# A change to a kernel

A Trainium2 kernel in raw Bass. Each change is traced through the code before it is run; then its result is given, and at the end why.

## The inputs

From the reference program:

~~~python
kernel_name = 'mk_prb_d1_jaxref_r2_24aaca'
_drawn_inputs = setup_inputs
def setup_inputs(seed: int=0):
    np.random.seed(seed)
    _w = jnp.asarray
    def _L0_attn_setup():
        import jax, jax.numpy as jnp
        import numpy as np
        EMB = 512
        HEADS = 16
        HEAD_DIM = EMB // HEADS
        key = jax.random.key(seed)
        ks = jax.random.split(key, 5)
        B, N = (2, 1024)
        x = jax.random.normal(ks[0], (B, N, EMB), dtype=jnp.float32)
        lim_qkv = 1.0 / np.sqrt(EMB)
        qkv_w = jax.random.uniform(ks[1], (3 * EMB, EMB), minval=-lim_qkv, maxval=lim_qkv, dtype=jnp.float32)
        qkv_b = jax.random.uniform(ks[2], (3 * EMB,), minval=-lim_qkv, maxval=lim_qkv, dtype=jnp.float32)
        proj_w = jax.random.uniform(ks[3], (EMB, EMB), minval=-lim_qkv, maxval=lim_qkv, dtype=jnp.float32)
        proj_b = jax.random.uniform(ks[4], (EMB,), minval=-lim_qkv, maxval=lim_qkv, dtype=jnp.float32)
        return {'x': x, 'qkv_w': qkv_w, 'qkv_b': qkv_b, 'proj_w': proj_w, 'proj_b': proj_b}
    _L0_attn_in = _L0_attn_setup()
    def _L0_ffn_setup():
        import jax, jax.numpy as jnp
        import numpy as np
        TOP_K = 2
        key = jax.random.key(seed)
        ks = jax.random.split(key, 6)
        B, S, D, E = (8, 2048, 512, 8)
        s = 1.0 / np.sqrt(D)
        return {'x': jax.random.normal(ks[0], (B, S, D), dtype=jnp.float32), 'Wr': jax.random.normal(ks[1], (D, E), dtype=jnp.float32) * s, 'br': jnp.zeros((E,), dtype=jnp.float32), 'W1': jax.random.normal(ks[2], (E, D, D), dtype=jnp.float32) * s, 'b1': jnp.zeros((E, D), dtype=jnp.float32), 'W2': jax.random.normal(ks[3], (E, D, D), dtype=jnp.float32) * s, 'b2': jnp.zeros((E, D), dtype=jnp.float32)}
    _L0_ffn_in = _L0_ffn_setup()
    _d = {'L0_attn_x': _L0_attn_in['x'], 'L0_attn_qkv_w': _L0_attn_in['qkv_w'], 'L0_attn_qkv_b': _L0_attn_in['qkv_b'], 'L0_attn_proj_w': _L0_attn_in['proj_w'], 'L0_attn_proj_b': _L0_attn_in['proj_b'], 'L0_ffn_Wr': _L0_ffn_in['Wr'], 'L0_ffn_br': _L0_ffn_in['br'], 'L0_ffn_W1': _L0_ffn_in['W1'], 'L0_ffn_b1': _L0_ffn_in['b1'], 'L0_ffn_W2': _L0_ffn_in['W2'], 'L0_ffn_b2': _L0_ffn_in['b2']}
    _x0 = _d['L0_attn_x']
    _d['L0_attn_x'] = jax.random.normal(jax.random.fold_in(jax.random.key(seed), 1), (4, 2048, 512), dtype=_x0.dtype)
    del _x0
    return _d
def setup_inputs(seed=0):
    import zlib
    import numpy as np
    out = dict(_drawn_inputs(seed))
    spreads = {'L0_ffn_br': (0.0, 0.1), 'L0_ffn_b1': (0.0, 0.1), 'L0_ffn_b2': (0.0, 0.1)}
    factors = {'L0_attn_qkv_w': 3.531, 'L0_attn_qkv_b': 4.175, 'L0_attn_proj_b': 3.037}
    for name, (base, spread) in spreads.items():
        noise = np.random.default_rng([zlib.crc32(name.encode()), seed]).standard_normal(out[name].shape)
        drawn = base * np.exp(spread * noise) if base else spread * noise
        out[name] = jnp.asarray(drawn.astype(out[name].dtype))
    for name, factor in factors.items():
        out[name] = (out[name] * factor).astype(out[name].dtype)
    return out
~~~

## The kernel

This version passes the check below. Parts that the changes do not touch are left out, as marked.

~~~python
import concourse.bass as bass
from concourse import mybir
from contextlib import ExitStack
F32 = mybir.dt.float32
F32R = mybir.dt.float32r
U32 = mybir.dt.uint32
ALU = mybir.AluOpType
ACT = mybir.ActivationFunctionType
AX = mybir.AxisListType
P = 128
B, N, C = 4, 2048, 512
H, D = 16, 32
E = 8
EPS = 1e-5
SCALE = float(D) ** -0.5
CC = C // P
TOK = 512
NCH = N // TOK
TT = TOK // P
HQ = H // 4
NQ = B * HQ
KT = N // P
def since(base, count):
    return max(base + count, 0) if isinstance(base, int) else base + count
def dense_stage(nc, x, x0, wqkvT, qk_bT, v_b, wr, br, w1, b1T, w2, b2, proj_b, qh_d, ql_d, kh_d, kl_d, v_d, y_d):
    NW = 3 * C
    WP = 2 * C
    ORDER = ["qk"] * 8 + ["v"] * 4 + ["h", "h", "t"] * 4
    PER = {k: ORDER.count(k) for k in ("qk", "v", "h", "t")}
    ctx = ExitStack()
    with ctx:
        def sb(name, shape, dt):
            return ctx.enter_context(nc.sbuf_tensor(name, shape, dt))
        def sem(name):
            return ctx.enter_context(nc.semaphore(name))
# ... lines 36 to 72 left out
        rot = [ctx.enter_context(nc.psum_tensor(f"rot{i}", [P, 512], F32)) for i in range(4)]
        acc = [ctx.enter_context(nc.psum_tensor(f"acc{i}", [P, 512], F32)) for i in range(TT)]
# ... lines 75 to 94 left out
        NPRE = CC * NW // WP
        NEXP = 2 * 2 * CC * C // WP
# ... lines 97 to 110 left out
        def used_hidden(b, i, j):
            if j == 1:
                return o_ready, b * NCH * TT + i * TT
            return h_used, since(b * NCH * 7, i * 7 + max(j - 1, 0))
        def bank_of_t(n):
            return n if n < TT else (8 + 4 + 3 * (n % TT) + 2) % 4
        def bank_of_h(j):
            return (8 + 4 + 3 * (j // 2) + j % 2) % 4
# ... lines 119 to 144 left out
                def picked(b):
                    return [sp.value_load(top_row[0:1, bass.ds(b * E + e, 1)], min_val=0, max_val=E - 1) for e in range(2)]
# ... lines 147 to 154 left out
                def turn(b, last):
                    pick = picked(b)
                    sp.wait_ge(gelu_done, b * NCH * PER["h"])
                    for e in range(2):
                        sp.dma_start(b1_sb[:, e, :], b1T[bass.ds(pick[e], 1), :, :].rearrange("a p c -> (a p) c")).then_inc(b1_ld, 16)
                    sp.wait_ge(y_added, b * NCH * TT)
                    for e in range(2):
                        sp.dma_start(x_res[:, e, :], b2[bass.ds(pick[e], 1), :].rearrange("a n -> (a n)").partition_broadcast(P)).then_inc(res_ld[e], 16)
                    for i in range(NCH):
                        tok = b * N + i * TOK
                        for m in range(8):
                            hi_d, lo_d = ((qh_d, ql_d), (kh_d, kl_d))[m // 4]
                            dst = slice(i * TOK, (i + 1) * TOK)
                            sp.wait_ge(qk_lo_done, b * NCH * 8 + i * 8 + m + 1)
                            sp.dma_start(hi_d[bass.ds(b * HQ + m % 4, 1), :, dst].rearrange("a p n -> (a p) n"),
                                         qk_hi[:, m % 2, :].bitcast(F32)).then_inc(qk_st[m % 2], 16)
                            sp.dma_start(lo_d[bass.ds(b * HQ + m % 4, 1), :, dst].rearrange("a p n -> (a p) n"),
                                         qk_lo[:, m % 2, :].bitcast(F32)).then_inc(qk_st[m % 2], 16)
                            if i == 0 and m < NEXP - 2:
                                load_piece(b, pick, m + 2)
                        for t in range(TT):
                            sp.wait_ge(v_done, b * NCH * TT + i * TT + t + 1)
                            sp.dma_start(v_d[bass.ds(b * HQ, HQ), :, i * TT + t, :].rearrange("q p d -> p q d"),
                                         v_out[:, t % 2, :].rearrange("p (q d) -> p q d", d=P)).then_inc(v_st[t % 2], 16)
                        if i == NCH - 1 and not last:
                            next_pick = picked(b + 1)
                            load_piece(b + 1, next_pick, 0)
                            load_piece(b + 1, next_pick, 1)
                        if not (last and i >= NCH - 2):
                            for t in range(TT):
                                sp.wait_ge(ready["t"], b * NCH * TT + i * TT + TT + t + 1)
                                sp.dma_start(xt[:, t, :], x[bass.ds(tok + 2 * TOK + t * P, P), :]).then_inc(x_ld[t], 16)
                        for t in range(TT):
                            if i == 0 and t < 2:
                                sp.wait_ge(bias_half, b + 1)
                            else:
                                sp.wait_ge(y_added, b * NCH * TT + i * TT + t - 1)
                            sp.dma_start(x_res[:, t % 2, :], x[bass.ds(tok + t * P, P), :]).then_inc(res_ld[t % 2], 16)
                            if t >= 2:
                                sp.wait_ge(y_done, b * NCH * TT + i * TT + t - 1)
                                sp.dma_start(y_d[bass.ds(tok + (t - 2) * P, P), :], y_out[:, t % 2, :]).then_inc(y_st[t % 2], 16)
                        for t in range(TT - 2, TT):
                            sp.wait_ge(y_done, b * NCH * TT + i * TT + t + 1)
                            sp.dma_start(y_d[bass.ds(tok + t * P, P), :], y_out[:, t % 2, :]).then_inc(y_st[t % 2], 16)
# ... lines 199 to 212 left out
                def inverse_deviation(rows, cols, count):
                    pool.wait_ge(var_ready, count)
                    pool.tensor_tensor(rstd[0:rows, 0:cols], var_eps[0:rows, 0:cols], minus_half[0:rows, 0:cols],
                                       ALU.pow).then_inc(rstd_done, 1)
# ... lines 217 to 220 left out
                def turn(b, last):
                    for i in range(NCH):
                        if not (last and i == NCH - 1):
                            inverse_deviation(P, TT, b * NCH + i + 3)
                        for j in range(8):
                            n = i * 8 + j
                            pool.wait_ge(h_hi_done, b * NCH * 8 + n + 1)
                            pool.wait_ge(*used_hidden(b, i, j))
                            pool.tensor_tensor(h_lo[:, n % 2, :], h_f[:, n % 2, :], h_hi[:, n % 2, :].bitcast(F32),
                                               ALU.subtract).then_inc(h_lo_done, 1)
                        for t in range(TT):
                            n = i * TT + t
                            if n == 0:
                                pool.wait_ge(bias_done, b + 1)
                            pool.wait_ge(y_added, b * NCH * TT + n + 1)
                            pool.tensor_tensor(y_out[:, t % 2, :], y_out[:, t % 2, :], y_bias[:, :], ALU.add).then_inc(y_done, 1)
# ... lines 237 to 242 left out
                def transposed_hi(b, n, s, t):
                    act.wait_ge(ready["t"], b * NCH * TT + n + 1)
                    act.activation(xnT_hi[:, s, :, t * P:(t + 1) * P],
                                   rot[bank_of_t(n)][:, :].rearrange("p (c n) -> p c n", n=P), ACT.Copy).then_inc(t_hi, 1)
                def dmas(k):
                    return 2 if (k * WP) % NW + WP > NW else 1
# ... lines 249 to 254 left out
                def turn(b, last):
                    for i in range(NCH):
                        for m in range(8):
                            n = i * 8 + m
                            act.wait_ge(ready["qk"], b * NCH * 8 + n + 1)
                            if n == 0:
                                act.wait_ge(const_ld, 80)
                            act.wait_ge(qk_st[m % 2], since(b * NCH * 4 * 32, (n // 2) * 32))
                            act.activation(qk_hi[:, m % 2, :], rot[m % 4][:, :], ACT.Identity,
                                           bias=qk_bias[:, m:m + 1]).then_inc(qk_hi_done, 1)
                            if i == 0:
                                before = dmas(1) + dmas(NPRE - 1) if m % 2 else dmas(0)
                                act.wait_ge(stage_ld[m % 2], 16 * before + 16 * (NEXP // 2 * b + m // 2 + 1))
                                act.wait_ge(o_ready, b * NCH * TT)
                                act.activation(we_flat[0][:, m * WP:(m + 1) * WP], stage[:, m % 2, :], ACT.Copy,
                                               scale=0.5 if m // 2 % 2 else 1.0).then_inc(w_hi_done, 1)
                        for j in range(8):
                            n = i * 8 + j
                            if n == 0:
                                act.wait_ge(b1_ld, b * 32 + 32)
                            act.wait_ge(ready["h"], b * NCH * 8 + n + 1)
                            act.wait_ge(h_lo_done, since(b * NCH * 8, n - 1))
                            act.activation(h_f[:, j % 2, :], rot[bank_of_h(j)][:, :], ACT.Gelu,
                                           bias=b1_sb[:, j // 4, j % 4:j % 4 + 1]).then_inc(gelu_done, 1)
                            if j % 2 and not (last and i == NCH - 1):
                                transposed_hi(b, i * TT + TT + j // 2, (i + 1) % 2, j // 2)
# ... lines 281 to 312 left out
                def norm_combine(b, n):
                    combine(P, TT, b * NCH * 9 + n * 9 + 6 + TT, b * NCH + n + 2)
# ... lines 315 to 344 left out
                def turn(b, last):
                    for i in range(NCH):
                        for m in range(8):
                            n = i * 8 + m
                            dve.wait_ge(qk_hi_done, b * NCH * 8 + n + 1)
                            dve.wait_ge(qk_st[m % 2], since(b * NCH * 4 * 32, (n // 2) * 32))
                            dve.scalar_tensor_tensor(out=qk_lo[:, m % 2, :], in0=rot[m % 4][:, :], scalar=qk_bias[:, m:m + 1],
                                                     in1=qk_hi[:, m % 2, :].bitcast(F32), op0=ALU.add,
                                                     op1=ALU.subtract).then_inc(qk_lo_done, 1)
                            if i == 0:
                                dve.wait_ge(w_hi_done, NEXP * b + NPRE + m + 1)
                                dve.scalar_tensor_tensor(out=we_flat[1][:, m * WP:(m + 1) * WP], in0=stage[:, m % 2, :],
                                                         scalar=0.5 if m // 2 % 2 else 1.0,
                                                         in1=we_flat[0][:, m * WP:(m + 1) * WP].bitcast(F32),
                                                         op0=ALU.mult, op1=ALU.subtract).then_inc(w_lo_done, 1)
                            if not (last and i == NCH - 1):
                                if 1 <= m < 5:
                                    norm_stats(b, i + 1, m - 1)
                                elif m == 5:
                                    norm_combine(b, i + 1)
                                elif m >= 6:
                                    norm_apply(b, i + 1, 2 * (m - 6))
                                    norm_apply(b, i + 1, 2 * (m - 6) + 1)
                        for t in range(TT):
                            n = i * TT + t
                            dve.wait_ge(ready["v"], b * NCH * TT + n + 1)
                            dve.wait_ge(v_st[t % 2], since(b * NCH * TT // 2 * 16, (n // 2) * 16))
                            dve.tensor_tensor(v_out[:, t % 2, :], rot[t % 4][:, :], v_bias[:, :], ALU.add).then_inc(v_done, 1)
                        if i == 0:
                            for e in range(2):
                                dve.wait_ge(res_ld[e], b * (NCH * TT // 2 + 1) * 16 + 16)
                            dve.wait_ge(y_done, b * NCH * TT)
                            dve.tensor_tensor(y_bias[:, :], x_res[:, 0, :], x_res[:, 1, :], ALU.add).then_inc(bias_half, 1)
                            dve.wait_ge(bias_half, b + 1)
                            dve.scalar_tensor_tensor(out=y_bias[:, :], in0=y_bias[:, :], scalar=0.5, in1=p_bias[:, :],
                                                     op0=ALU.mult, op1=ALU.add).then_inc(bias_done, 1)
                        for j in range(8):
                            n = i * 8 + j
                            dve.wait_ge(gelu_done, b * NCH * 8 + n + 1)
                            dve.wait_ge(*used_hidden(b, i, j))
                            dve.tensor_copy(h_hi[:, j % 2, :], h_f[:, j % 2, :]).then_inc(h_hi_done, 1)
                            if j % 2 and not (last and i == NCH - 1):
                                transposed_lo(b, i * TT + TT + j // 2, (i + 1) % 2, j // 2)
                        for t in range(TT):
                            n = i * TT + t
                            dve.wait_ge(o_ready, b * NCH * TT + n + 1)
                            dve.wait_ge(res_ld[t % 2], b * (NCH * TT // 2 + 1) * 16 + (n // 2 + 2) * 16)
                            dve.wait_ge(y_st[t % 2], since(b * NCH * TT // 2 * 16, (n // 2) * 16))
                            dve.tensor_tensor(y_out[:, t % 2, :], acc[t][:, :], x_res[:, t % 2, :], ALU.add).then_inc(y_added, 1)
                turn(0, False)
                with dve.Fori(1, B - 1) as b:
                    turn(b, False)
                turn(B - 1, True)
            @block.tensor
            def _(pe):
                pe.wait_ge(ident_ok, 1)
                pe.wait_ge(x0_norm, 1)
                for c in range(CC):
                    last_op = pe.transpose(rot[0][:, c * B:(c + 1) * B], x0_sb[:, c * P:(c + 1) * P], ident[0:B, 0:B])
                last_op.then_inc(x0_tr, 1)
                pe.wait_ge(x0_sbd, 1)
                def transpose_tile(b, n, t):
                    pe.wait_ge(ln_done, b * NCH * TT + n + 1)
                    for c in range(CC):
                        op = pe.transpose(rot[bank_of_t(n)][:, c * P:(c + 1) * P], xt[:, t, c * P:(c + 1) * P], ident[:, :])
                    op.then_inc(ready["t"], 1)
                def split_product(out, pairs, start, stop):
                    for k, ((lh, ll), (rh, rl)) in enumerate(pairs):
                        pe.matmul(out, lh, rh, start=start and k == 0, stop=False)
                        pe.matmul(out, lh, rl, start=False, stop=False)
                        op = pe.matmul(out, ll, rh, start=False, stop=stop and k == len(pairs) - 1)
                    return op
                for t in range(TT):
                    transpose_tile(0, t, t)
                pe.wait_ge(const_ld, 80)
                for c in range(CC):
                    last_op = pe.matmul(acc[0][0:B, 0:E], x0T[:, c, :], wr_sb[:, c, :], start=(c == 0), stop=(c == CC - 1))
                last_op.then_inc(x0_sc, 1)
                pe.wait_ge(x0_step, 1)
                def turn(b, last):
                    for i in range(NCH):
                        s = i % 2
                        pe.wait_ge(t_hi, b * NCH * TT + (i + 1) * TT)
                        pe.wait_ge(t_lo, b * NCH * TT + (i + 1) * TT)
                        if i == 0:
                            pe.wait_ge(w_lo_done, b * NEXP + NPRE)
                        u = 0
                        for m in range(8):
                            if m > 0:
                                pe.wait_ge(*used_bank(b, i, u, last))
                            cols = slice(m * P, (m + 1) * P)
                            split_product(rot[u % 4][:, :], [((wq_hi[:, c, cols], wq_lo[:, c, cols]), (xnT_hi[:, s, c, :], xnT_lo[:, s, c, :]))
                                                             for c in range(CC)], True, True).then_inc(ready["qk"], 1)
                            u += 1
                        for t in range(TT):
                            pe.wait_ge(*used_bank(b, i, u, last))
                            rows = slice(t * P, (t + 1) * P)
                            split_product(rot[u % 4][:, :], [((xnT_hi[:, s, c, rows], xnT_lo[:, s, c, rows]), (wq_hi[:, c, 2 * C:], wq_lo[:, c, 2 * C:]))
                                                             for c in range(CC)], True, True).then_inc(ready["v"], 1)
                            u += 1
                        for j in range(9):
                            if j < 8:
                                if i == 0:
                                    pe.wait_ge(w_lo_done, b * NEXP + NPRE + (j // 4 + 1) * 4)
                                pe.wait_ge(*used_bank(b, i, u, last))
                                e, cols = j // 4, slice(j % 4 * P, (j % 4 + 1) * P)
                                split_product(rot[u % 4][:, :], [((we_hi[:, e, 0, c, cols], we_lo[:, e, 0, c, cols]), (xnT_hi[:, s, c, :], xnT_lo[:, s, c, :]))
                                                                 for c in range(CC)], True, True).then_inc(ready["h"], 1)
                                u += 1
                            if j % 2 and j < 8:
                                if not (last and i == NCH - 1):
                                    pe.wait_ge(*used_bank(b, i, u, last))
                                    transpose_tile(b, i * TT + TT + j // 2, j // 2)
                                u += 1
                            if j > 0:
                                k = j - 1
                                pe.wait_ge(h_hi_done, b * NCH * 8 + i * 8 + k + 1)
                                pe.wait_ge(h_lo_done, b * NCH * 8 + i * 8 + k + 1)
                                for t in range(TT):
                                    if k == 0:
                                        pe.wait_ge(y_added, since(b * NCH * TT, i * TT + t + 1 - TT))
                                    rows = slice(t * P, (t + 1) * P)
                                    op = split_product(acc[t][:, :], [((h_hi[:, k % 2, rows], h_lo[:, k % 2, rows]),
                                                                       (we_hi[:, k // 4, 1, k % 4, :], we_lo[:, k // 4, 1, k % 4, :]))],
                                                       k == 0, k == 7)
                                    if k == 7:
                                        op.then_inc(o_ready, 1)
                                if k < 7:
                                    op.then_inc(h_used, 1)
                turn(0, False)
                with pe.Fori(1, B - 1) as b:
                    turn(b, False)
                turn(B - 1, True)
def attention_stage(nc, qh_d, ql_d, kh_d, kl_d, v_d, inv_d, o_d):
    R = 3 * D
    QC = N // TOK
    UN = 4 * TT * (N // 512)
    NP = KT // 2
    QR = 4 * TOK // P
    SLOTS = 7
    AHEAD = 6
    SB = 3
    RING = 4
    def pair_slots(group):
        a, b, c, d = 0, 1, 2, 3
        for _ in range(group):
            a, b, c, d = c, b, d, a
        return a, b, c, d
    NA, NJ = NP + 1, 4
    PARTS = [(2, 0, False, 7), (4, 0, True, 10), (0, NA, False, 11)]
    NS = len(PARTS)
    ctx = ExitStack()
    with ctx:
        def sb(name, shape, dt):
            return ctx.enter_context(nc.sbuf_tensor(name, shape, dt))
        def sem(name):
            return ctx.enter_context(nc.semaphore(name))
        k_x = [sb(f"k_x{i}", [R + 1, 4, N], F32R) for i in range(2)]
        q_x = [sb(f"q_x{i}", [R + 1, 4, TOK], F32R) for i in range(QC)]
        v_sb = [sb(f"v_sb{i}", [P, KT, P], F32) for i in range(2)]
        p_sb = sb("p_sb", [P, SLOTS, 4, TOK], F32)
        p_pair = sb("p_pair", [P, 4, 4, TOK], F32)
        ones = sb("ones", [P, D], F32)
        ident = sb("ident_b", [P, P], F32)
        unit_max = sb("unit_max", [P, 4 * TT, N // 512], F32)
        row_max = sb("row_max", [P, 4 * TT], F32)
        shift = sb("shift", [4 * TT, P], F32R)
        o_raw = sb("o_raw", [P, TOK], F32)
        sum_raw = sb("sum_raw", [P, TOK], F32)
        o_inv = sb("o_inv", [P, TOK], F32)
        sum_t = sb("sum_t", [P, QR], F32)
        inv_t = sb("inv_t", [P, QR], F32)
        st_ps = [ctx.enter_context(nc.psum_tensor(f"st_ps{i}", [P, TOK], F32)) for i in range(SB)]
        mx_ps = [ctx.enter_context(nc.psum_tensor(f"mx_ps{i}", [P, 512], F32)) for i in range(RING)]
        o_ps = ctx.enter_context(nc.psum_tensor("o_ps", [P, TOK], F32))
        k_ld = [sem(f"k_ld{i}") for i in range(2)]
        head_ld = [sem(f"head_ld{i}") for i in range(4)]
        q_ld = [sem(f"q_ld{i}") for i in range(QC)]
        v_ld = [sem(f"v_ld{i}") for i in range(2)]
        shift_ld, o_st = sem("shift_ld"), sem("o_st")
        zeroed, ident_ok, ones_ok = sem("zeroed_b"), sem("ident_ok_b"), sem("ones_ok")
        st_ready, unit_ready, rows_ready = sem("st_ready"), sem("unit_ready"), sem("rows_ready")
        pv_done, sum_done = sem("pv_done"), sem("sum_done")
        exp_done, o_copied, shift_done = sem("exp_done"), sem("o_copied"), sem("shift_done")
        bank_read, max_done, inv_done, o_done = sem("bank_read"), sem("max_done"), sem("inv_done"), sem("o_done")
        pair_done, joined = sem("pair_done"), sem("joined")
        sum_ld, inv_st, inv_ld = sem("sum_ld"), sem("inv_st"), sem("inv_ld")
        G = 2 * QC
        TURNS = NQ // 2
        SK = 4 * KT
        STEPS = ["USUSUSUVUSSUSUSUS", "USUSUSUVUSSUSUSUS", "USUSUSUVZUSSUSUSUS", "USUSUSUVZUSSUSUSUS",
                 "USUSUSUVUSSUSUSUS", "USUSUSUVUSSUSUSUS", "USUSUSUVTUSSUSUSUS", "USUSUSUVZUSSUSUSUS"]
        FIRST = sum(s.count("U") for s in STEPS[AHEAD:])
        PARTS_AT = [at for _, _, _, at in PARTS]
        FILLS = [(j, i, step) for j in range(NP) for i, step in enumerate(STEPS[j]) if step in "UTZ"]
        PLACE = {(j, i): p for p, (j, i, _) in enumerate(FILLS)}
        PLACES = -(-len(FILLS) // RING) * RING
        TURNED = [p for p, (_, _, step) in enumerate(FILLS) if step == "T"][0]
        UNIT_PLACE = [p for p, (j, _, step) in enumerate(FILLS) if step == "U" and j >= AHEAD]
        UNIT_PLACE += [p for p, (j, _, step) in enumerate(FILLS) if step == "U" and j < AHEAD]
        def filled(step, j, g, first, last):
            if step == "U":
                return not (last and g + (2 if j >= AHEAD else 1) >= G) and (g > -2 or j >= AHEAD)
            return step == "Z" and not (first and (g < 0 or g == 0 and j + NP in PARTS_AT))
        def reads(g, place, first, last):
            if place < 0:
                return reads(g - 1, place + PLACES, first, last)
            if g < 0 and not first:
                return -sum(step != "T" for _, _, step in FILLS[place + 1:])
            return sum(filled(step, j, n, first, last) for n in range(-2 if first else 0, g + 1)
                       for p, (j, _, step) in enumerate(FILLS) if n < g or p <= place)
        READS = sum(step != "T" for _, _, step in FILLS)
        FIRST_READS = reads(G - 1, PLACES, True, False)
        def read_count(L, g, place, first, last):
            n = reads(g, place, first, last)
            return n if first else (L * G + g + 1) * READS + (n + FIRST_READS - (G + g + 1) * READS)
        PARTS_IN = sum(at < NP for at in PARTS_AT)
        LAST_PART = PARTS_AT[-1]
        PART_PLACE = {at: PLACE[at % NP, STEPS[at % NP].index("Z")] for at in PARTS_AT}
        PARTS_BY = {at: n + 1 for n, at in enumerate(PARTS_AT)}
        ALL_READS = read_count(TURNS - 1, G - 1, PLACES, False, True)
        def part_before(at):
            if at == PARTS_AT[0]:
                return 0
            old = PARTS_AT[PARTS_AT.index(at) - 1]
            return PART_PLACE[old] - (PLACES if at >= NP > old else 0)
        def unit_at(j, i):
            steps = "".join(STEPS[AHEAD if j >= AHEAD else 0:j]) + STEPS[j][:i]
            return steps.count("U") + (0 if j >= AHEAD else FIRST)
        def units_of(j):
            return [unit_at(j, i) for i, step in enumerate(STEPS[j]) if step == "U"]
        def bank(g, m):
            return (g * SK + m) % SB
        def score_read(g, m):
            if m >= SB or g > 0:
                return g * SK + m - SB + 1
            return [n for n in range(-SB, 0) if bank(G, n) == bank(0, m)][0] + 1
        assert units_of(AHEAD - 1)[-1] == UN - 1 and "".join(STEPS).count("U") == UN and TURNED >= RING
        assert all(step.count("S") == 8 for step in STEPS)
        with nc.Block() as block:
            @block.sync
            def _(sp):
                def load_keys(it, u, heads):
                    for part, src in enumerate((kh_d, kh_d, kl_d)):
                        sp.dma_start(k_x[u][part * D:(part + 1) * D, heads, :].bitcast(F32),
                                     src[it, heads.start * D:heads.stop * D, :].rearrange("(h d) n -> d h n", d=D)).then_inc(k_ld[u], 16)
                def load_values(it, u):
                    sp.dma_start(v_sb[u][:, :, :], v_d[it, :, :, :]).then_inc(v_ld[u], 16)
                def load_queries(it, qc):
                    for part, src in enumerate((qh_d, ql_d, qh_d)):
                        sp.dma_start(q_x[qc][part * D:(part + 1) * D, :, :].bitcast(F32),
                                     src[it, :, qc * TOK:(qc + 1) * TOK].rearrange("(h d) n -> d h n", d=D)).then_inc(q_ld[qc], 16)
                def load_shift(count, qc):
                    sp.wait_ge(shift_done, count)
                    sp.dma_start(q_x[qc][R:R + 1, :, :].bitcast(F32),
                                 shift[:, :].bitcast(F32)).then_inc(shift_ld, 16)
                def spread_sums(read):
                    sp.wait_ge(bank_read, read)
                    sp.dma_start(sum_t[:, :], sum_raw[0:P:D, :]).then_inc(sum_ld, 16)
                def spread_inverse(count):
                    sp.wait_ge(inv_done, count)
                    sp.dma_start(inv_d.rearrange("h (r n) -> (h r) n", n=QR), inv_t[:, :]).then_inc(inv_st, 16)
                    sp.wait_ge(inv_st, count * 16)
                    if not (isinstance(count, int) and count == 1):
                        sp.wait_ge(o_st, (count - 1) * 16)
                    for h in range(4):
                        sp.dma_start(o_inv[h * D:(h + 1) * D, :], inv_d[h, :].partition_broadcast(D)).then_inc(inv_ld, 16)
                def store_group(turn0, it, qc, count):
                    dst = o_d[it, :, qc * TOK:(qc + 1) * TOK]
                    sp.lower_val(dst.offset * 4)
                    sp.wait_ge(o_done, count)
                    sp.dma_start(dst, o_inv[:, :]).then_inc(o_st, 16)
                load_queries(0, 0)
                for h in range(4):
                    for part, src in enumerate((kh_d, kh_d, kl_d)):
                        sp.dma_start(k_x[0][part * D:(part + 1) * D, h, :].bitcast(F32), src[0, h * D:(h + 1) * D, :]).then_inc(head_ld[h], 16)
                for qc in range(1, QC):
                    load_queries(0, qc)
                load_values(0, 0)
                load_shift(1, 0)
                def turn(L, first, last):
                    for g in range(G):
                        u, qc = g // QC, g % QC
                        it, more = L * 2 + u, not (last and u == 1)
                        if qc == 0 and more:
                            sp.wait_ge(pv_done, L * G * KT + g * KT)
                            load_keys(it + 1, 1 - u, slice(0, 2))
                        if qc > 0 and more:
                            sp.wait_ge(st_ready, L * G * SK + g * SK)
                            if qc < 3:
                                load_keys(it + 1, 1 - u, slice(qc + 1, qc + 2))
                            else:
                                load_values(it + 1, 1 - u)
                            load_queries(it + 1, qc - 1)
                        if qc == 0 and not (first and u == 0):
                            sp.wait_ge(st_ready, L * G * SK + g * SK)
                            load_queries(it, QC - 1)
                        if not (first and g == 0):
                            spread_sums(read_count(L, g, PART_PLACE[LAST_PART], first, last))
                        if not (last and g == G - 1):
                            load_shift(L * G + g + 2, (qc + 1) % QC)
                        if not (first and g == 0):
                            spread_inverse(L * G + g)
                            store_group(L, it - 1 if qc == 0 else it, (qc - 1) % QC, L * G + g)
# ... lines 649 to 651 left out
                turn(TURNS - 1, False, True)
                spread_sums(ALL_READS + len(PARTS_AT) - PARTS_IN)
                spread_inverse(NQ * QC)
                store_group(0, NQ - 1, QC - 1, NQ * QC)
# ... lines 656 to 668 left out
                def normalise(count):
                    pool.wait_ge(inv_ld, count * 64)
                    pool.wait_ge(o_copied, count)
                    pool.tensor_tensor(o_inv[:, :], o_raw[:, :], o_inv[:, :], ALU.mult).then_inc(o_done, 1)
# ... lines 673 to 677 left out
                def join(into, slot):
                    pool.dma_start(p_pair[:, into, :, :], p_pair[:, slot, :, :], accum_op=ALU.add).then_inc(joined, 16)
# ... lines 680 to 716 left out
            def _(act):
                def turn_shift(count):
                    act.wait_ge(rows_ready, count)
                    if not (isinstance(count, int) and count == 1):
                        act.wait_ge(shift_ld, (count - 1) * 16)
                    act.activation(shift[:, :], mx_ps[TURNED % RING][0:4 * TT, 0:P], ACT.Copy, scale=-1.0).then_inc(shift_done, 1)
                def copy_o(count):
                    act.wait_ge(pv_done, count * KT)
# ... lines 725 to 727 left out
                def turn(L, first, last):
                    for g in range(G):
                        for kt in range(KT):
                            n = g * KT + kt
                            for h in range(4):
                                m = 4 * kt + h
                                if m == 3 and not (first and g == 0):
                                    copy_o(L * G + g)
                                if m == 8 * AHEAD + 3 and not (last and g == G - 1):
                                    turn_shift(L * G + g + 2)
                                act.wait_ge(st_ready, L * G * SK + 4 * n + h + 1)
                                if h == 0:
                                    act.wait_ge(pv_done, since(L * G * KT, n - SLOTS + 1))
                                    old = n - SLOTS
                                    act.wait_ge(pair_done, since(L * G * NA, old // KT * NA + old % KT // 2 + 1))
                                act.activation(p_sb[:, (L * G * KT + n) % SLOTS, h, :], st_ps[bank(g, m)][:, :], ACT.Exp,
                                               scale=SCALE).then_inc(exp_done, 1)
# ... lines 745 to 750 left out
            def _(dve):
                def unit(base, n):
                    dve.wait_ge(unit_ready, base + n + 1)
                    dve.reduce_max(unit_max[:, n // 4, n % 4:n % 4 + 1], mx_ps[UNIT_PLACE[n] % RING][:, :], AX.X).then_inc(bank_read, 1)
                def rows(count, read):
                    dve.wait_ge(bank_read, read)
                    dve.wait_ge(rows_ready, count - 1)
                    dve.reduce_max(row_max[:, :], unit_max[:, :, :], AX.X).then_inc(max_done, 1)
                def gather(groups, at, place, read):
                    dve.wait_ge(sum_done, groups * NS + PARTS_BY[at])
                    if at == PARTS_AT[0]:
                        if not (isinstance(groups, int) and groups == 0):
                            dve.wait_ge(sum_ld, groups * 16)
                        dve.tensor_copy(sum_raw[:, :], mx_ps[place % RING][:, :]).then_inc(bank_read, 1)
                    else:
                        dve.wait_ge(bank_read, read)
                        dve.tensor_tensor(sum_raw[:, :], mx_ps[place % RING][:, :], sum_raw[:, :], ALU.add).then_inc(bank_read, 1)
                def invert(count):
                    dve.wait_ge(sum_ld, count * 16)
# ... lines 770 to 779 left out
                def turn(L, first, last):
                    for g in range(G):
                        for j in range(NP):
                            ahead = 2 if j >= AHEAD else 1
                            units = 0
                            for i, step in enumerate(STEPS[j]):
                                if step == "U":
                                    n, units = unit_at(j, i), units + 1
                                    if not (last and g + ahead >= G):
                                        if n == 0:
                                            dve.wait_ge(max_done, L * G + g + 2)
                                        unit((L * G + g + ahead) * UN, n)
                                    if j == AHEAD - 1 and units == 3 and not (first and g == 0):
                                        invert(L * G + g)
                                elif step == "Z" and j in PARTS_AT:
                                    gather(L * G + g, j, PLACE[j, i], read_count(L, g, part_before(j), first, last))
                                elif step == "Z" and not (first and g == 0):
                                    gather(L * G + g - 1, j + NP, PLACE[j, i], read_count(L, g, part_before(j + NP), first, last))
                            if j == AHEAD - 1 and not (last and g + ahead >= G):
                                rows(L * G + g + 2, read_count(L, g, PLACE[j, STEPS[j].rindex("U")], first, last))
                turn(0, True, False)
                for L in range(1, TURNS - 1):
                    turn(L, False, False)
                turn(TURNS - 1, False, True)
                for n, at in enumerate(PARTS_AT[PARTS_IN:]):
                    gather(NQ * QC - 1, at, PART_PLACE[at], ALL_READS + n)
                invert(NQ * QC)
            @block.tensor
            def _(pe):
                def emptied(L, g, place, first, last):
                    if place - RING == TURNED:
                        pe.wait_ge(shift_done, L * G + g + 2)
                    elif not (first and reads(g, place - RING, first, last) == 0):
                        pe.wait_ge(bank_read, read_count(L, g, place - RING, first, last))
                def unit(n, u, qc):
                    h, t, kc = n // (4 * TT), n // 4 % TT, n % 4
                    pe.matmul(mx_ps[UNIT_PLACE[n] % RING][:, :], q_x[qc][0:R, h, t * P:(t + 1) * P], k_x[u][0:R, h, kc * 512:(kc + 1) * 512],
                              start=True, stop=True).then_inc(unit_ready, 1)
                def turn_rows(count):
                    pe.wait_ge(max_done, count)
                    pe.transpose(mx_ps[TURNED % RING][0:4 * TT, 0:P], row_max[:, :], ident[:, :]).then_inc(rows_ready, 1)
                def values(L, n, u, kt):
                    pe.wait_ge(exp_done, L * G * SK + 4 * n + 4)
                    for h in range(4):
                        rows = slice(h * D, (h + 1) * D)
                        op = pe.matmul(o_ps[rows, :], v_sb[u][:, kt, rows], p_sb[:, (L * G * KT + n) % SLOTS, h, :], start=(kt == 0), stop=(kt == KT - 1))
                    op.then_inc(pv_done, 1)
                def sums(L, g, i, place):
                    joins, adds, in_d, at = PARTS[i]
                    slot = pair_slots(L * G + g)[3 if in_d else 0]
                    if joins:
                        pe.wait_ge(joined, ((L * G + g) * NJ + joins) * 16)
                    else:
                        pe.wait_ge(pair_done, (L * G + g) * NA + adds)
                    for h in range(4):
                        op = pe.matmul(mx_ps[place % RING][h * D:(h + 1) * D, :], ones[:, :], p_pair[:, slot, h, :],
                                       start=True, stop=True)
                    op.then_inc(sum_done, 1)
                pe.wait_ge(q_ld[0], 48)
                for n in range(UN):
                    if n % (4 * TT) == 0:
                        pe.wait_ge(head_ld[n // (4 * TT)], 48)
                    emptied(0, -2 if n < FIRST else -1, UNIT_PLACE[n], True, False)
                    unit(n, 0, 0)
                pe.wait_ge(ident_ok, 1)
                pe.wait_ge(ones_ok, 3)
                pe.wait_ge(q_ld[1], 48)
                for j in range(AHEAD, NP):
                    for i, step in enumerate(STEPS[j]):
                        if step == "U":
                            emptied(0, -1, PLACE[j, i], True, False)
                            unit(unit_at(j, i), 0, 1)
                        elif step == "T":
                            emptied(0, -1, TURNED, True, False)
                            turn_rows(1)
                def turn(L, first, last):
                    for g in range(G):
                        u, qc = g // QC, g % QC
                        def next_unit(j, i):
                            n = unit_at(j, i)
                            ahead = 2 if j >= AHEAD else 1
                            nu, nq = (g + ahead) % G // QC, (g + ahead) % QC
                            if last and g + ahead >= G:
                                return
                            if n == 0:
                                pe.wait_ge(q_ld[nq], (L * 2 + (g + ahead) // QC + 1) * 48)
                                if (g + ahead) // QC > 0 or not first:
                                    pe.wait_ge(k_ld[nu], (L + (g + ahead) // G + nu) * 144)
                            emptied(L, g, PLACE[j, i], first, last)
                            unit(n, nu, nq)
                        def scores(m):
                            kt, h = m // 4, m % 4
                            if m == 0:
                                pe.wait_ge(shift_ld, (L * G + g + 1) * 16)
                            pe.wait_ge(exp_done, since(L * G * SK, score_read(g, m)))
                            pe.matmul(st_ps[bank(g, m)][:, :], k_x[u][:, h, kt * P:(kt + 1) * P], q_x[qc][:, h, :],
                                      start=True, stop=True).then_inc(st_ready, 1)
                        def products(j):
                            if j == 0:
                                if not (first and g == 0):
                                    for kt in (KT - 2, KT - 1):
                                        values(L, (g - 1) * KT + kt, (g - 1) % G // QC, kt)
                                return
                            if j == 1:
                                pe.wait_ge(v_ld[u], (L + 1) * 16)
                                if not (first and g == 0):
                                    pe.wait_ge(o_copied, L * G + g)
                            for kt in (2 * j - 2, 2 * j - 1):
                                values(L, g * KT + kt, u, kt)
                        def sum_parts(j, place):
                            mine = j in PARTS_AT
                            if not mine and first and g == 0:
                                return
                            emptied(L, g, place, first, last)
                            if last and (g == G - 1 or g == G - 2 and j > AHEAD):
                                pe.wait_ge(shift_done, L * G + G)
                            for i, (_, _, _, at) in enumerate(PARTS):
                                if at == (j if mine else j + NP):
                                    sums(L, g if mine else g - 1, i, place)
                        for j in range(NP):
                            for i, step in enumerate(STEPS[j]):
                                if step == "U":
                                    next_unit(j, i)
                                elif step == "S":
                                    scores(8 * j + STEPS[j][:i].count("S"))
                                elif step == "V":
                                    products(j)
                                elif step == "Z":
                                    sum_parts(j, PLACE[j, i])
                                elif not (last and g == G - 1):
                                    emptied(L, g, TURNED, first, last)
                                    turn_rows(L * G + g + 2)
                turn(0, True, False)
                for L in range(1, TURNS - 1):
                    turn(L, False, False)
                turn(TURNS - 1, False, True)
                for kt in (KT - 2, KT - 1):
                    values(TURNS - 1, (G - 1) * KT + kt, 1, kt)
                pe.wait_ge(bank_read, ALL_READS)
                for i in range(NS):
                    if PARTS[i][3] >= NP:
                        sums(TURNS - 1, G - 1, i, PART_PLACE[PARTS[i][3]])
def output_stage(nc, proj_wT, o_d, y_d, out):
    NC2 = B * NCH
    ctx = ExitStack()
    with ctx:
        def sb(name, shape, dt):
            return ctx.enter_context(nc.sbuf_tensor(name, shape, dt))
        def sem(name):
            return ctx.enter_context(nc.semaphore(name))
        w_f = sb("w_f", [P, CC, C], F32)
        w_hi = sb("w_hi", [P, CC, C], F32R)
        w_lo = sb("w_lo", [P, CC, C], F32R)
        o_in = sb("o_in", [P, 4, CC, TOK], F32)
        o_hi = sb("o_hi", [P, 2, CC, TOK], F32R)
        o_lo = sb("o_lo", [P, 2, CC, TOK], F32R)
        y_in = sb("y_in", [P, 4, TT, C], F32)
        ps = [ctx.enter_context(nc.psum_tensor(f"ps{i}", [P, 512], F32)) for i in range(8)]
        w_ld = [sem(f"w_ld{c}") for c in range(CC)]
        w_hi_done, w_lo_done = sem("w_hi_done_c"), sem("w_lo_done_c")
        o_ld = [sem(f"o_ld{i}") for i in range(4)]
        y_ld = [sem(f"y_ld{i}") for i in range(4)]
        out_st = [sem(f"out_st{i}") for i in range(4)]
        hi_done, lo_done, prod_done, sum_done = sem("hi_done"), sem("lo_done"), sem("prod_done"), sem("out_added")
        with nc.Block() as block:
            @block.sync
            def _(sp):
                for c in range(CC):
                    sp.dma_start(w_f[:, c, :], proj_wT[c * P:(c + 1) * P, :]).then_inc(w_ld[c], 16)
                def load_o(b, i):
                    sp.dma_start(o_in[:, i, :, :], o_d[bass.ds(b * HQ, HQ), :, i * TOK:(i + 1) * TOK].rearrange("q p n -> p q n")).then_inc(o_ld[i], 16)
                def load_y(b, i):
                    sp.dma_start(y_in[:, i, :, :], y_d[bass.ds(b * N + i * TOK, TOK), :].rearrange("(t p) n -> p t n", p=P)).then_inc(y_ld[i], 16)
                for i in range(NCH):
                    load_o(0, i)
                    load_y(0, i)
                def turn(b, first, last):
                    for i in range(NCH):
                        if not last:
                            sp.wait_ge(lo_done, b * NCH * CC + (i + 1) * CC)
                            load_o(b + 1, i)
                        sp.wait_ge(sum_done, b * NCH * TT + (i + 1) * TT)
                        sp.dma_start(out[bass.ds(b * N + i * TOK, TOK), :].rearrange("(t p) n -> p t n", p=P), y_in[:, i, :, :]).then_inc(out_st[i], 16)
                        if i == 0 and not first:
                            sp.wait_ge(out_st[NCH - 1], b * 16)
                            load_y(b, NCH - 1)
                        elif i > 0 and not last:
                            sp.wait_ge(out_st[i - 1], b * 16 + 16)
                            load_y(b + 1, i - 1)
                turn(0, True, False)
                with sp.Fori(1, B - 1) as b:
                    turn(b, False, False)
                turn(B - 1, False, True)
                for s in range(4):
                    sp.wait_ge(out_st[s], B * 16)
            @block.scalar
            def _(act):
                for c in range(CC):
                    act.wait_ge(w_ld[c], 16)
                    act.activation(w_hi[:, c, :], w_f[:, c, :], ACT.Copy).then_inc(w_hi_done, 1)
                def turn(b):
                    for i in range(NCH):
                        act.wait_ge(o_ld[i], b * 16 + 16)
                        act.wait_ge(prod_done, since(b * NCH * TT, (i - 1) * TT))
                        for c in range(CC):
                            act.activation(o_hi[:, i % 2, c, :], o_in[:, i, c, :], ACT.Copy).then_inc(hi_done, 1)
                turn(0)
                with act.Fori(1, B) as b:
                    turn(b)
            @block.vector
            def _(dve):
                for c in range(CC):
                    dve.wait_ge(w_hi_done, c + 1)
                    dve.tensor_tensor(w_lo[:, c, :], w_f[:, c, :], w_hi[:, c, :].bitcast(F32), ALU.subtract).then_inc(w_lo_done, 1)
                def split(b, i):
                    dve.wait_ge(prod_done, since(b * NCH * TT, (i - 1) * TT))
                    for c in range(CC):
                        dve.wait_ge(hi_done, b * NCH * CC + i * CC + c + 1)
                        dve.tensor_tensor(o_lo[:, i % 2, c, :], o_in[:, i % 4, c, :], o_hi[:, i % 2, c, :].bitcast(F32),
                                          ALU.subtract).then_inc(lo_done, 1)
                split(0, 0)
                def turn(b, last):
                    for i in range(NCH):
                        if not (last and i == NCH - 1):
                            split(b, i + 1)
                        dve.wait_ge(y_ld[i], b * 16 + 16)
                        for t in range(TT):
                            n = i * TT + t
                            dve.wait_ge(prod_done, b * NCH * TT + n + 1)
                            dve.tensor_tensor(y_in[:, i, t, :], ps[n % 8][:, :], y_in[:, i, t, :], ALU.add).then_inc(sum_done, 1)
                turn(0, False)
                with dve.Fori(1, B - 1) as b:
                    turn(b, False)
                turn(B - 1, True)
            @block.tensor
            def _(pe):
                pe.wait_ge(w_lo_done, CC)
                def turn(b):
                    for i in range(NCH):
                        pe.wait_ge(lo_done, b * NCH * CC + (i + 1) * CC)
                        for t in range(TT):
                            n = i * TT + t
                            pe.wait_ge(sum_done, since(b * NCH * TT, n - 7))
                            rows = slice(t * P, (t + 1) * P)
                            for c in range(CC):
                                pe.matmul(ps[n % 8][:, :], o_hi[:, i % 2, c, rows], w_hi[:, c, :], start=(c == 0), stop=False)
                                pe.matmul(ps[n % 8][:, :], o_hi[:, i % 2, c, rows], w_lo[:, c, :], start=False, stop=False)
                                op = pe.matmul(ps[n % 8][:, :], o_lo[:, i % 2, c, rows], w_hi[:, c, :], start=False, stop=(c == CC - 1))
                            op.then_inc(prod_done, 1)
                turn(0)
                with pe.Fori(1, B) as b:
                    turn(b)
def block_kernel(nc, x, qkv_wT, qk_bT, v_b, proj_wT, proj_b, wr, br, w1, b1T, w2, b2, out):
    def scratch(name, shape):
        return nc.dram_tensor(name, shape, F32, kind="Internal").ap()
    qh_d, ql_d, kh_d, kl_d, o_d = (scratch(n, (NQ, P, N)) for n in ("q_hi_d", "q_lo_d", "k_hi_d", "k_lo_d", "o_d"))
    v_d = scratch("v_d", (NQ, P, KT, P))
    y_d = scratch("y_d", (B * N, C))
    x0 = x[:, 0, :]
    xf = x.rearrange("b n c -> (b n) c")
    of = out.rearrange("b n c -> (b n) c")
    dense_stage(nc, xf, x0, qkv_wT, qk_bT, v_b, wr, br, w1, b1T, w2, b2, proj_b, qh_d, ql_d, kh_d, kl_d, v_d, y_d)
    inv_d = scratch("inv_d", (4, TOK))
    attention_stage(nc, qh_d, ql_d, kh_d, kl_d, v_d, inv_d, o_d)
    output_stage(nc, proj_wT, o_d, y_d, of)
def kernel(**inputs):
    import numpy as np
    import concourse.bacc as bacc
    from concourse.bass_utils import run_bass_kernel_spmd
    a = {k: np.asarray(v) for k, v in inputs.items()}
    arrays = {
        "x": a["L0_attn_x"],
        "qkv_wT": a["L0_attn_qkv_w"].T,
        "qk_bT": a["L0_attn_qkv_b"][0:2 * C].reshape(2 * CC, P).T,
        "v_b": a["L0_attn_qkv_b"][2 * C:],
        "proj_wT": a["L0_attn_proj_w"].T,
        "proj_b": a["L0_attn_proj_b"],
# ... lines 1057 to 1065 left out
    args = [nc.dram_tensor(k, v.shape, mybir.dt.from_np(v.dtype), kind="ExternalInput").ap() for k, v in arrays.items()]
    args.append(nc.dram_tensor("out", (B, N, C), F32, kind="ExternalOutput").ap())
# ... lines 1068 to 1071 left out
~~~

## The check

Each version is built for the chip and then run in the instruction-level simulator with its race detector on. The run must end, and the outputs must be finite and agree with the reference within bounds. A version can fail by a data race, a semaphore race, a deadlock, NaN or inf, wrong values, a read of memory that it has not written, or a refusal by the build. The simulator fills memory that was never written with NaN and refuses most reads of bytes that still belong to an earlier tile.

## Change 1, to the kernel above

~~~diff
--- before.py
+++ after.py
@@ -483,8 +483,8 @@
     QR = 4 * TOK // P
     SLOTS = 7
     AHEAD = 6
-    SB = 3
-    RING = 4
+    SB = 4
+    RING = 3
     def pair_slots(group):
         a, b, c, d = 0, 1, 2, 3
         for _ in range(group):
@@ -915,9 +915,9 @@
                 turn(TURNS - 1, False, True)
                 for kt in (KT - 2, KT - 1):
                     values(TURNS - 1, (G - 1) * KT + kt, 1, kt)
-                pe.wait_ge(bank_read, ALL_READS)
                 for i in range(NS):
                     if PARTS[i][3] >= NP:
+                        pe.wait_ge(bank_read, ALL_READS + PARTS_AT[PARTS_IN:].index(PARTS[i][3]))
                         sums(TURNS - 1, G - 1, i, PART_PLACE[PARTS[i][3]])
 def output_stage(nc, proj_wT, o_d, y_d, out):
     NC2 = B * NCH
~~~

### Trace

1. The hunks.
   - Hunk 1 sets `SB = 4` and `RING = 3`. This touches the `st_ps` and `mx_ps` lists, `bank`, `score_read`, `PLACES`, `emptied`, `part_before`, and every `place % RING`.
   - Hunk 2 moves the tail `pe.wait_ge(bank_read, ALL_READS)` into the loop over `PARTS` and adds `PARTS_AT[PARTS_IN:].index(...)`.

2. Space. The tensors are 4 `st_ps` + 3 `mx_ps` + 1 `o_ps`, each [P, 512] fp32. That is eight 2 KiB banks, the eight that the Trainium skill (PSUM page) gives per partition. SBUF is unchanged.

3. Score banks. `SK` = 64, so `bank(g, m)` is m % 4.
   - For g = 0, `score_read` takes n in -4..-1 with equal residue. m = 0 gives -4+1 = -3 and m = 3 gives 0.
   - At L = 1, m = 0 waits for `exp_done` 512-3 = 509. Exp number 508 (from 0) read bank 0, so the last reader is covered.
   - Middle: g = 3, m = 10 waits 192+7 = 199, i.e. exp 198, bank 2; score 202 is bank 2.
   - ACT reads through the same `bank(g, m)`.

4. Places. Each `STEPS` string has 8 U; Z is in strings 2, 3, 7 and T in 6. `FILLS` has 68 entries: Z at 20, 29, 63 and `TURNED` = 54. `PLACES` becomes 69, so place 68 does not exist. Does the wrap still name the right bank?
   - Place 0 (bank 0) looks back to 66, bank 0.
   - Place 1 looks to 67, bank 1.
   - Place 2 (bank 2) looks to 68. `reads(g-1, 68)` counts through 67, later than the true last user 65. DVE makes that read without needing place 2, so the wait is stricter yet satisfiable.

5. Counts for `first=False`. At g = 0, place 0: `reads(-1, 66)` = -1, from `FILLS[67:]`. `read_count(1, 0, -3)` is 9·67 + (-1 + `FIRST_READS` - 9·67) = `FIRST_READS` - 1: all but place 67. `part_before(10)` = 63-69 = -6 resolves to place 63 of the group before. Both agree with DVE's order.

6. Prologue, g = -2. Units 0..15 take places 50..67 without 54 and 63.
   - Place 53 waits for one read (place 50), 55 for three, 56 for four.
   - Place 57 has 57-3 = `TURNED` and waits `shift_done` >= 0, which holds nothing. Is bank 0 still being read from place 51? Place 55 already waited for three reads, 50, 51 and 52, so PE's earlier wait closes it.
   - Place 66 waits `reads(-2, 63)`, through 62; the last bank 0 user is 60.

7. T in steady state. Place 54 is bank 0 and waits for place 51's read. Place 57 waits `shift_done` g+2, ACT's read of the transpose. Can that wait lock? `turn_shift` sits before ACT's score 51. In `STEPS[6]`, PE issues 48, 49, 50, then V, T, U(55), 51, 52, U(56), 53, and only then U(57). Everything ACT needs from PE is already issued; `products(6)` has supplied values through kt 11, against a need of `pv_done` 6 at kt 12.

8. Sums in the ring. 20 and 29 are now both bank 2; 63 and 54 are both bank 0.
   - Place 29 waits through 26, which includes 20's gather; 23 waits for 20; 66 waits for 63.
   - Last turn, g = 6: units 55..62 are unfilled, so Z at 63 is the next writer of bank 0 after T. Its `emptied` counts DVE reads only and says nothing of ACT. The line `g == G - 2 and j > AHEAD` adds `shift_done` L*G+G, exactly g+2.
   - Last turn, g = 7: 20 waits for all of g = 6; 29 waits for 20's gather; 63 for both.

9. Tail. `PARTS_IN` = 1, the remaining parts are 10 and 11, both bank 2. Under one wait, part 11 would overwrite part 10 during its gather. Now part 10 waits `ALL_READS`, and part 11 waits `ALL_READS + 1`. DVE's `gather(..., ALL_READS + n)` for n = 0 needs `sum_done` 3·groups+2 and raises `bank_read` to `ALL_READS + 1`. No cycle: that gather needs only part 10's sums. SP's `spread_sums(ALL_READS + 2)` matches two gathers. Only DVE raises `bank_read` in the printed lines.

10. Other stalls from the shorter ring. `invert` in step 5 waits for `sum_ld`, which SP issues after place 29's gather; PE passed that place earlier. `spread_inverse` follows `load_shift`, whose condition ACT reaches at score 51, so PE's stop at 57 instead of 58 adds no link. The bodies of `invert`, `pair`, the Pool turn and DVE's prologue are partly left out and are not guessed at.

11. Weighing. No printed line yields a fault. The riskiest access is part 11's matmul into bank 2 at the tail, closed by `ALL_READS + PARTS_AT[PARTS_IN:].index(PARTS[i][3])`; next is Z 63 after T in group 6, closed by the `shift_done` wait. The forecast is that the version passes, with leftover doubt only about unseen prologue lines.

Verdict before the run: it passes the check (chance of passing: 91 in 100).

### Result

The version passed the check. It also gave the right result on a Trainium2 chip.

## Why change 1 passed

A near version failed with a data race:

~~~text
PsumBankConflict: PSUM bank conflict (core 0): PE WRITE(mx_ps2) and the earlier DVE READ(mx_ps2) both use PSUM bank 6, partitions 0-31, and nothing orders them: the earlier instruction is DVE instruction #5161 and engine PE is only synchronized with DVE instructions through #5160.
Prior Instruction I-33256 : DVE TensorTensor wait:S[bank_read]>=4286 out=[dt.float32@sum_raw_set:[[512, 128], [1, 512]]] in=[dt.float32@mx_ps2_set:[[512, 128], [1, 512]], dt.float32@sum_raw_set:[[512, 128], [1, 512]]] op=AluOpType.add  update:S[bank_read]++1
[cut]
~~~

From that version to this one:

~~~diff
--- before.py
+++ after.py
@@ -916,7 +916,7 @@
                 for kt in (KT - 2, KT - 1):
                     values(TURNS - 1, (G - 1) * KT + kt, 1, kt)
-                pe.wait_ge(bank_read, ALL_READS)
                 for i in range(NS):
                     if PARTS[i][3] >= NP:
+                        pe.wait_ge(bank_read, ALL_READS + PARTS_AT[PARTS_IN:].index(PARTS[i][3]))
                         sums(TURNS - 1, G - 1, i, PART_PLACE[PARTS[i][3]])
 def output_stage(nc, proj_wT, o_d, y_d, out):
~~~

The weakest point is the tail of `attention_stage`. With `RING = 3`, parts 10 and 11 sit at places 20 and 29. Both are residue 2, so both use `mx_ps[2]`; under `RING = 4` they fell on residues 0 and 1, and those separate banks let the single `pe.wait_ge(bank_read, ALL_READS)` suffice.

The near version kept that single wait, so PE could write part 11's sums while DVE still read part 10's. The message names this pair: PE WRITE(mx_ps2) against DVE TensorTensor waiting for `bank_read` >= 4286. That number is `ALL_READS`: 64 groups of 64 units give 4096, plus 190 gathers inside the turns. It marks the `gather` with n = 0, part 10's. PE was ordered only through DVE #5160; the read is #5161.

The moved wait asks for `ALL_READS` before part 10 and `ALL_READS + 1` before part 11, and part 10's gather supplies that increment. From PE the gather needs only part 10's `sum_done`; its other wait, `bank_read` >= `ALL_READS`, is met by DVE's own earlier reads, so no cycle arises. The deciding rule, that two engines may not use one bank and quadrant unordered, is in the message and the PSUM skill page; the reuse comes from the code.

Elsewhere, place 63 now shares `mx_ps[0]` with the transpose at 54. In group 6 of the last turn, `pe.wait_ge(shift_done, L * G + G)` orders it after ACT's read.

The trace in hindsight. The forecast was right. Step 9 decided it: it put parts 10 and 11 on bank 2, named the overwrite a single wait would allow, and found the gather that raises `bank_read` to `ALL_READS + 1`. The near run reports exactly that write and read as unordered. The recount gives 68 fills, `PLACES` 69, `TURNED` 54 and 67 reads a group, as the trace has them. Step 10 left `invert`, `pair`, the Pool turn and DVE's prologue open; the simulator pass and the correct chip result settle that doubt for this build. The overwrite itself on a chip is not run.

To carry over. When a PSUM ring is shortened, recompute place modulo ring for every user, the epilogue's included: two that used separate banks may now share a bank and quadrant, and the second write then has to be ordered after the first one's reader, as the moved wait does here.
